# A change to a kernel

A Trainium2 kernel in raw Bass. Each change is traced through the code before it is run; then its result is given, and at the end why.

## The inputs

The reference program's inputs, by name, type and shape:

~~~text
x: float32 [4096, 128]
adj: float32 [4096, 4096]
L0_gnn_W: float32 [128, 128]
L0_gnn_b: float32 [128]
L1_gnn_W_msg: float32 [128, 128]
L1_gnn_b_msg: float32 [128]
L1_gnn_W_ih: float32 [384, 128]
L1_gnn_W_hh: float32 [384, 128]
L1_gnn_b_ih: float32 [384]
L1_gnn_b_hh: float32 [384]
L2_gnn_W_in: float32 [128, 128]
L2_gnn_W_out: float32 [128, 128]
L3_gnn_t: float32 [1]
L3_gnn_alpha: float32 [1]
L3_gnn_W: float32 [128, 128]
L3_gnn_b: float32 [128]
~~~

## The kernel

This version passes the check below.

~~~python
import concourse.bass as bass
from concourse import mybir
from contextlib import ExitStack
N = 4096
F = 128
P = 128
GC = 1024
NG = N // GC
GB = GC // P
NB = N // P
JB = 2
VU = GC // (JB * P)
NU = NB // JB
BANK = 512
CH = GC // BANK
CB = BANK // P
RAW = 4
SPLIT = 3
EPS = 1e-5
L0, L1, L2, L2T, L3 = range(5)
LAYER = [0, 1, 2, 2, 3]
SWEEP_ORDER = ("0R " * NU + "1R " * 6 + "10 1R " * VU + "1R " * 2 + "20 2R " * VU + "30 21 2R " * VU
               + "31 3R " * VU + "32 " * VU)
def sweep():
    rest = {i: [(j, k) for j in range(i, NG) for k in range(VU)] for i in range(NG)}
    shared = {(i, j): list(range(VU)) for i in range(NG) for j in range(i)}
    out = []
    for row, what in SWEEP_ORDER.split():
        i = int(row)
        if what == "R":
            out.append((i, *rest[i].pop(0), [], "rows"))
        else:
            out.append((i, int(what), shared[i, int(what)].pop(0), [L0], "rows"))
    return out
def visits():
    out = []
    out += [(2, 2, [L0], "cols"), (3, 3, [L0], "cols"), (2, 3, [L0], "cols"),
            (1, 1, [L0], "cols"), (1, 3, [L0, L1], "cols"), (1, 2, [L0, L1], "cols"),
            (0, 3, [L0, L1], "cols"), (0, 2, [L0, L1], "cols"), (0, 1, [L0, L1], "cols"), (0, 0, [L0], "cols")]
    out += [(3, 2, [L1], "cols"), (2, 1, [L1], "cols"), (0, 0, [L1], ""), (2, 3, [L1], ""), (1, 1, [L1], ""),
            (1, 0, [L1], "cols"), (2, 2, [L1], ""), (2, 0, [L1, L2], "cols"),
            (3, 0, [L1, L2], "cols"), (3, 3, [L1], ""), (3, 1, [L1, L2], "cols")]
    out += [(g, j, [L2T], "") for g, j in ((3, 0), (3, 1), (3, 2), (2, 0), (2, 1), (3, 3), (2, 2))]
    out += [(3, 2, [L2], ""), (3, 3, [L2], ""), (2, 3, [L2T], ""), (2, 1, [L2], ""), (2, 2, [L2], ""), (2, 3, [L2, L3], "")]
    out += [(1, j, [L2T], "") for j in range(NG)] + [(1, 3, [L2, L3], ""), (1, 2, [L2, L3], ""),
                                                     (1, 0, [L2], ""), (1, 1, [L2], "")]
    out += [(0, j, [L2T], "") for j in range(NG)] + [(0, 3, [L2, L3], ""), (0, 2, [L2, L3], ""),
                                                     (0, 1, [L2, L3], ""), (0, 0, [L2], "")]
    out += [(g, j, [L3], "") for g, j in ((3, 3), (3, 2), (3, 1), (1, 1), (3, 0), (1, 0), (0, 0),
                                          (2, 1), (2, 2), (2, 0))]
    return out
VISITS = visits()
SWEEP = len(sweep())
LOADS = sweep() + [(g, j, k, products, sums) for g, j, products, sums in VISITS for k in range(VU)]
UNITS = len(LOADS)
ALL = sorted((g, j, k) for g in range(NG) for j in range(NG) for k in range(VU))
for _p in (L0, L1, L2, L2T, L3):
    assert sorted((g, j, k) for g, j, k, ps, _ in LOADS if _p in ps) == ALL
for _kind in ("rows", "cols"):
    assert sorted((g, j, k) for g, j, k, _, sums in LOADS if sums == _kind) == ALL
COLUMNS_DONE = 1 + max(unit for unit, load in enumerate(LOADS) if load[4] == "cols")
ROW_END = [1 + max(u for u in range(SWEEP) if LOADS[u][0] == g) for g in range(NG)]
REST = [[u for u in range(SWEEP) if LOADS[u][0] == g and not LOADS[u][3]] for g in range(NG)]
REST_END = [units[-1] + 1 for units in REST]
def shared_before(g, unit):
    return sum(load[0] == g and bool(load[3]) for load in LOADS[:unit])
PASS_ENDS = [SWEEP] + [SWEEP + VU * visits for visits in (10, 21, len(VISITS) - 10, len(VISITS))]
SAVED_AFTER = {(L1, 3, 2)}
class Run:
    def __init__(self, p, g, first):
        self.p, self.g, self.first, self.last = p, g, first, first
    @property
    def closed(self):
        return self.last + 1
def runs():
    out, open_run = [], {}
    for v, (g, j, k, products, _) in enumerate(LOADS):
        stage = sum(v >= end for end in PASS_ENDS)
        for p in products:
            if (p, g, stage) not in open_run:
                open_run[p, g, stage] = Run(p, g, v)
                out.append(open_run[p, g, stage])
            open_run[p, g, stage].last = v
            if (p, g, j) in SAVED_AFTER and k == VU - 1:
                del open_run[p, g, stage]
    for r in out:
        same = [s for s in out if (s.p, s.g) == (r.p, r.g)]
        r.final = r is same[-1]
        r.has_partial = r.final and len(same) > 1
    freed = [-1, -1]
    before = [None, None]
    for v in range(UNITS):
        for r in [r for r in out if r.first == v]:
            r.bank = min((0, 1), key=lambda b: freed[b])
            assert freed[r.bank] < v
            r.before = before[r.bank]
            before[r.bank], freed[r.bank] = r, r.last
    return out
RUNS = runs()
TURN_AT, PROJECT_AT = {L0: -1, L1: 1, L3: -1}, {L0: 3, L2: 2, L2T: 2, L3: 3}
MSG_AT, GATES_AT, MIX_AT = 2, (4, 6), 11
TAKE_AT, SCALE_AT, HIGH_AT = 2, {L2: 5, L2T: 5, L3: 6}, {L0: 7, L1: 16, L2: 12}
ACT_NORM_AT = {L1: (16, 16), L2: (10, 11)}
ACT_MSG_AT, ACT_GATES_AT, ACT_NEW_AT = 4, (6, 9), (7, 10)
OWN_AT, ADD_OWN_AT = {L0: -2, L1: 1, L3: -2}, (3, 1)
RESIDUAL_AT = {L0: 5, L1: 13, L2: 6, L2T: 6, L3: 7}
STATS_AT, NORM_AT, LOW_AT = {L0: (5, 5), L1: (13, 14), L2: (7, 8)}, {L0: 6, L1: 15, L2: 9}, {L0: 8, L1: 17, L2: 13}
DVE_NEW_AT, DVE_MIX_AT = (6, 9), (8, 11)
ROW_STATS_AT, ROW_NORM_AT = -6, -5
ROW_COPY_AT, ROW_SPREAD_AT = (2, 2, 2, 1), (2, 2, 2, 1)
ROW_SAVE_AT, ROW_HIGH_AT, ROW_LOW_AT = (4, 4, 4, 2), (5, 5, 5, 3), (6, 6, 6, 4)
BIAS_AT = [SWEEP + at for at in (26, 24, -2, 3)]
SPAN = {L0: 4, L1: 11, L2: 4, L2T: 4, L3: 4}
TAIL = 19
class Epilogue:
    def __init__(self, run, start):
        self.run, self.p, self.g, self.start = run, run.p, run.g, start
        run.epilogue = self
def epilogues():
    out, free = [], 0
    for r in sorted((r for r in RUNS if r.final), key=lambda r: (r.last, r.p)):
        out.append(Epilogue(r, max(r.closed, free)))
        free = out[-1].start + SPAN[r.p]
    return out
EPILOGUES = epilogues()
def shifts_before(k):
    return sum(NORM_OF[LAYER[e.p] + 1, e.g] < k for e in EPILOGUES if e.p in ACT_NORMED)
def before(e, products):
    return sum(x.p in products for x in EPILOGUES[:EPILOGUES.index(e)])
PROJ = (L0, L2, L2T, L3)
SELF = (L0, L1, L3)
ACT_SCALED = (L2, L2T, L3)
ACT_NORMED = (L1, L2)
NORM = (L0, L1, L2)
NORM_OF = {(0, g): g for g in range(NG)}
for _e in EPILOGUES:
    if _e.p in NORM:
        NORM_OF[LAYER[_e.p] + 1, _e.g] = NG + before(_e, NORM)
SPLIT_NO = {}
for _u in range(UNITS):
    if LOADS[_u][3]:
        SPLIT_NO[_u] = len(SPLIT_NO)
def splits_before(unit):
    return sum(u < unit for u in SPLIT_NO)
def takes(on_vector):
    out = {}
    for r in sorted(RUNS, key=lambda r: (take_unit(r), r.last, not r.final, r.p)):
        if r.has_partial == on_vector:
            out[r] = len(out)
    return out
def take_unit(r):
    return (r.epilogue.start if r.final and r.p != L1 else r.closed) + TAKE_AT
ACT_TAKES, DVE_TAKES = takes(False), takes(True)
W0, WMSG, WIH, WHH, WIN, WOUT, W3 = 0, 1, 2, 5, 8, 9, 10
NPAR = 11
WEIGHT = {L0: W0, L2: WIN, L2T: WOUT, L3: W3}
BR0, BR3 = 0, 1
BMSG, BIH, BHH = 0, 1, 4
NCOL = 7
def build_gnn(nc, x_in, a_rows, a_cols, params, rows, alpha, out):
    F32, F32R = mybir.dt.float32, mybir.dt.float32r
    ACT = mybir.ActivationFunctionType
    ALU = mybir.AluOpType
    AX = mybir.AxisListType
    ctx = ExitStack()
    with ctx:
        def sb(name, shape, dt=F32):
            return ctx.enter_context(nc.sbuf_tensor(name, shape, dt))
        def sem(name):
            return ctx.enter_context(nc.semaphore(name))
        raw = sb("raw", [P, RAW, JB * GC])
        a_high = sb("a_high", [P, SPLIT, JB * GC], F32R)
        a_low = sb("a_low", [P, SPLIT, JB * GC], F32R)
        x = sb("x", [P, NB, F])
        h_high = [sb(f"h_high{i}", [P, NB, F], F32R) for i in range(2)]
        h_low = [sb(f"h_low{i}", [P, NB, F], F32R) for i in range(2)]
        partial = [sb(f"partial{i}", [P, GC]) for i in range(NG)]
        par = sb("par", [P, NPAR * P + NCOL])
        cols = par[:, NPAR * P:]
        brow = sb("brow", [P, 2, F])
        alpha_col = sb("alpha_col", [P, 1])
        ybuf = sb("ybuf", [P, 2 * GC])
        y = ybuf[:, 0:GC]
        hsT = ybuf[:, GC:2 * GC]
        work = sb("work", [P, 2 * GC])
        tn = work[:, 0:GC]
        upd = work[:, GC:2 * GC]
        rrow = work[0:1, GC:2 * GC]
        msgT = y
        gate_r = sb("gate_r", [P, BANK])[:, :]
        gate_z, new_n = (upd[:, i * BANK:(i + 1) * BANK] for i in range(2))
        ident = sb("ident", [P, P])
        ones = sb("ones", [P, P])
        ones_r = sb("ones_r", [P, P], F32R)
        rsum = sb("rsum", [P, NB])
        csum = sb("csum", [P, NB])
        cpart = sb("cpart", [P, NG, NB])
        scale = {p: sb(f"scale{p}", [P, NB]) for p in PROJ}
        flag = sb("flag", [P, 2, NB])
        gbias = sb("gbias", [P, 2])
        one_m_a = sb("one_m_a", [P, 1])
        stats = sb("stats", [P, GB, 6])
        mv = sb("mv", [P, GB, 2])
        veps = sb("veps", [P, GB])
        rstd = sb("rstd", [P, GB])
        shift = sb("shift", [P, GB])
        mhalf = sb("mhalf", [P, GB])
        dplus = sb("dplus", [P, GB])
        dgrp = sb("dgrp", [P, GB])
        acc = ctx.enter_context(nc.psum_tensor("acc", [P, 2, GC], F32))
        E = ctx.enter_context(nc.psum_tensor("E", [P, 4, BANK], F32))
        def bank(i):
            return E[:, i, :]
        def banks(i):
            return E[:, i:i + 2, :].rearrange("p a b -> p (a b)")
        def row_bank(g):
            return 2 * (g % 2)
        def w(i):
            return par[:, bass.ts(i, P)]
        def group(t, g):
            return t[:, g * GB:(g + 1) * GB, :]
        halves = [range(GB // 2), range(GB // 2, GB)]
        def blocks(flat):
            return flat.rearrange("p (b f) -> p b f", f=F)
        def partial_of(p, g):
            return partial[g - 2 if p == L2 else g]
        x_loaded = sem("x_loaded")
        params_in = sem("params_in")
        rows_in = sem("rows_in")
        consts = sem("consts")
        rounded = sem("rounded")
        landed = [sem(f"landed{i}") for i in range(RAW)]
        act_unit = sem("act_unit")
        dve_unit = sem("dve_unit")
        pe_unit = sem("pe_unit")
        act_take = sem("act_take")
        dve_take = sem("dve_take")
        rows_folded = sem("rows_folded")
        row_done = sem("row_done")
        row_copied = sem("row_copied")
        row_spread = sem("row_spread")
        rows_saved = sem("rows_saved")
        d_ready = sem("d_ready")
        small = sem("small")
        degrees_done = sem("degrees_done")
        stats_done = sem("stats_done")
        moments = sem("moments")
        var_ready = sem("var_ready")
        rstd_ready = sem("rstd_ready")
        weighted = sem("weighted")
        shift_ready = sem("shift_ready")
        normed = sem("normed")
        high_ready = sem("high_ready")
        h_ready = sem("h_ready")
        bias_added = sem("bias_added")
        own_ready = sem("own_ready")
        self_turned = sem("self_turned")
        self_added = sem("self_added")
        selfT_ready = sem("selfT_ready")
        projected = sem("projected")
        scaled = sem("scaled")
        biased = sem("biased")
        x_new = sem("x_new")
        msg_done = sem("msg_done")
        msg_ready = sem("msg_ready")
        gates_done = sem("gates_done")
        r_ready = sem("r_ready")
        z_ready = sem("z_ready")
        reset_done = sem("reset_done")
        new_sum = sem("new_sum")
        n_ready = sem("n_ready")
        mixing = sem("mixing")
        mixed = sem("mixed")
        mix_turned = sem("mix_turned")
        x_gru = sem("x_gru")
        stored = sem("stored")
        def wait(eng, semaphore, count):
            if count > 0:
                eng.wait_ge(semaphore, count)
        def sum_taken(eng, run):
            if run.has_partial:
                wait(eng, dve_take, DVE_TAKES[run] + 1)
            else:
                wait(eng, act_take, ACT_TAKES[run] + 1)
        def first_run(p, g):
            return next(r for r in RUNS if (r.p, r.g) == (p, g))
        def final_run(p, g):
            return next(r for r in RUNS if (r.p, r.g) == (p, g) and r.final)
        def partial_free(eng, r):
            if r.p == L1 and not r.has_partial and (r.g > 0 or r.final):
                if r.g > 0:
                    sum_taken(eng, final_run(L0, r.g))
            elif r.p == L2:
                wait(eng, msg_done, r.g - 2 + 1)
            elif r.p == L3 and r.g == 2:
                wait(eng, msg_done, 3)
            elif r.p == L3:
                sum_taken(eng, final_run(L2, 3 if r.g == 1 else 2))
        def workspace_free(eng, e):
            wait(eng, rows_folded, NG)
            wait(eng, projected, before(e, PROJ))
            wait(eng, mix_turned, before(e, (L1,)))
        block = ctx.enter_context(nc.Block())
        @block.sync
        def _(sp):
            for unit in range(UNITS):
                g, j, k, products, _ = LOADS[unit]
                source = a_cols if products == [L2T] else a_rows
                wait(sp, dve_unit, unit - RAW + 1)
                sp.dma_start(raw[:, unit % RAW, :], source[g * NU + j * VU + k])\
                    .then_inc(landed[unit % RAW], 16)
                if unit == RAW:
                    sp.dma_start(x[:, :, :], x_in.rearrange("(b p) f -> p b f", p=P)).then_inc(x_loaded, 16)
                    sp.dma_start(par[:, :], params).then_inc(params_in, 16)
                    for r in range(2):
                        sp.dma_start(brow[:, r, :], rows[r:r + 1, :].partition_broadcast(P)).then_inc(rows_in, 16)
                    sp.dma_start(alpha_col[:, :], alpha.partition_broadcast(P)).then_inc(rows_in, 16)
            for e in EPILOGUES:
                if e.p == L3:
                    sp.wait_ge(x_new, before(e, PROJ) + 1)
                    sp.dma_start(out.rearrange("(b p) f -> p b f", p=P)[:, e.g * GB:(e.g + 1) * GB, :],
                                 group(x, e.g)).then_inc(stored, 16)
            sp.wait_ge(stored, 16 * NG)
        @block.gpsimd
        def _(pool):
            nc.gpsimd.memset(ones[:, :], 1.0).then_inc(consts, 1)
            nc.gpsimd.memset(mhalf[:, :], -0.5).then_inc(consts, 1)
            nc.gpsimd.memset(ident[:, :], 0.0).then_inc(consts, 1)
            pool.wait_ge(consts, 3)
            nc.gpsimd.affine_select(out=ident[:, :], in_=ident[:, :], compare_op=ALU.not_equal, fill=1.0,
                                    base=0, pattern=[[-1, P]], channel_multiplier=1).then_inc(consts, 1)
            def reciprocal_std(k):
                pool.wait_ge(var_ready, k + 1)
                nc.gpsimd.tensor_tensor(rstd[:, :], veps[:, :], mhalf[:, :], ALU.pow).then_inc(rstd_ready, 1)
            for g in range(NG):
                reciprocal_std(g)
                pool.wait_ge(rows_saved, g + 1)
                nc.gpsimd.tensor_tensor(dgrp[:, :], dplus[:, :], mhalf[:, :], ALU.pow).then_inc(d_ready, 1)
            with pool.Fori(NG, len(NORM_OF)) as k:
                reciprocal_std(k)
        @block.scalar
        def _(act):
            act.wait_ge(consts, 4)
            nc.scalar.copy(ones_r[:, :], ones[:, :]).then_inc(rounded, 1)
            def normalize(k, g, half):
                act.wait_ge(shift_ready, shifts_before(k) + 1)
                wait(act, h_ready, k)
                for b in halves[half]:
                    last = nc.scalar.activation(tn[:, bass.ts(b, F)], x[:, g * GB + b, :], ACT.Relu,
                                                scale=rstd[:, b:b + 1], bias=shift[:, b:b + 1])
                if half == 1:
                    last.then_inc(normed, 1)
            def high_part(k, layer, g):
                act.wait_ge(normed, k + 1)
                nc.scalar.activation(group(h_high[layer % 2], g), blocks(tn), ACT.Relu).then_inc(high_ready, 1)
            def weight(g):
                act.wait_ge(normed, g + 1)
                act.wait_ge(d_ready, g + 1)
                for b in range(GB):
                    last = nc.scalar.activation(tn[:, bass.ts(b, F)], tn[:, bass.ts(b, F)], ACT.Relu,
                                                scale=dgrp[:, b:b + 1])
                last.then_inc(weighted, 1)
                act.wait_ge(weighted, g + 1)
            def take(r):
                act.wait_ge(pe_unit, splits_before(r.closed))
                if r.final and r.p != L1:
                    workspace_free(act, r.epilogue)
                    target = hsT if r.p == L2 else y
                else:
                    partial_free(act, r)
                    target = partial_of(r.p, r.g)[:, :]
                if r.p == L3:
                    nc.scalar.activation(target, acc[:, r.bank, :], ACT.Copy, scale=alpha_col[:, 0:1])\
                        .then_inc(act_take, 1)
                else:
                    nc.scalar.copy(target, acc[:, r.bank, :]).then_inc(act_take, 1)
            def take_self(e):
                act.wait_ge(self_turned, before(e, SELF) + 1)
                workspace_free(act, e)
                nc.scalar.copy(hsT, banks(2)).then_inc(selfT_ready, 1)
            def scale_projection(e):
                act.wait_ge(projected, before(e, PROJ) + 1)
                wait(act, x_new, before(e, PROJ))
                act.wait_ge(degrees_done, 2 if e.p == L2T else 1)
                for b in range(GB):
                    last = nc.scalar.activation(upd[:, bass.ts(b, F)], bank(b // CB)[:, bass.ts(b % CB, P)], ACT.Copy,
                                                scale=scale[e.p][:, e.g * GB + b:e.g * GB + b + 1])
                last.then_inc(scaled, 1)
            def message(e):
                act.wait_ge(msg_done, before(e, (L1,)) + 1)
                wait(act, projected, before(e, PROJ))
                nc.scalar.activation(msgT, banks(0), ACT.Relu, bias=cols[:, BMSG:BMSG + 1]).then_inc(msg_ready, 1)
            def gates(q):
                act.wait_ge(gates_done, q + 1)
                wait(act, mixed, q)
                nc.scalar.activation(gate_r, bank(2), ACT.Sigmoid, bias=gbias[:, 0:1]).then_inc(r_ready, 1)
                nc.scalar.activation(gate_z, bank(3), ACT.Sigmoid, bias=gbias[:, 1:2]).then_inc(z_ready, 1)
            def new_state(q):
                act.wait_ge(new_sum, q + 1)
                nc.scalar.activation(new_n, new_n, ACT.Tanh, bias=cols[:, BIH + 2:BIH + 3]).then_inc(n_ready, 1)
            def epilogue(e, at):
                if at == TAKE_AT and e.p == L1:
                    take_self(e)
                if e.p in ACT_SCALED and at == SCALE_AT[e.p]:
                    scale_projection(e)
                if e.p == L1:
                    if at == ACT_MSG_AT:
                        message(e)
                    for c in range(CH):
                        q = CH * before(e, (L1,)) + c
                        if at == ACT_GATES_AT[c]:
                            gates(q)
                        if at == ACT_NEW_AT[c]:
                            new_state(q)
                if e.p in ACT_NORMED:
                    for half in range(2):
                        if at == ACT_NORM_AT[e.p][half]:
                            normalize(NG + before(e, NORM), e.g, half)
                if e.p in NORM and at == HIGH_AT[e.p]:
                    high_part(NG + before(e, NORM), LAYER[e.p] + 1, e.g)
            for unit in range(UNITS + TAIL):
                for e in EPILOGUES:
                    epilogue(e, unit - e.start)
                for r in ACT_TAKES:
                    if take_unit(r) == unit:
                        take(r)
                for g in range(NG):
                    if unit == ROW_END[g] + ROW_HIGH_AT[g]:
                        weight(g)
                        high_part(g, 0, g)
                if unit not in SPLIT_NO:
                    continue
                _, j, k, _, sums = LOADS[unit]
                s = SPLIT_NO[unit]
                act.wait_ge(landed[unit % RAW], 16 * (unit // RAW + 1))
                wait(act, pe_unit, s - SPLIT + 1)
                if sums == "cols":
                    for jb in range(JB):
                        b = j * GB + k * JB + jb
                        last = nc.scalar.activation(a_high[:, s % SPLIT, bass.ts(jb, GC)],
                                                    raw[:, unit % RAW, bass.ts(jb, GC)], ACT.Copy,
                                                    accum_out=cpart[:, LOADS[unit][0], b:b + 1])
                    last.then_inc(act_unit, 1)
                else:
                    nc.scalar.copy(a_high[:, s % SPLIT, :], raw[:, unit % RAW, :]).then_inc(act_unit, 1)
        @block.vector
        def _(dve):
            done = [0]
            def step(ins):
                done[0] += 1
                ins.then_inc(small, 1)
                dve.wait_ge(small, done[0])
            def statistics(k, g, half):
                wait(dve, h_ready, k)
                for b in halves[half]:
                    last = nc.vector.bn_stats(stats[:, b, :], x[:, g * GB + b, :])
                if half == 0:
                    return
                last.then_inc(stats_done, 1)
                dve.wait_ge(stats_done, k + 1)
                for b in range(GB):
                    last = nc.vector.bn_aggr(mv[:, b, :], stats[:, b, :])
                last.then_inc(moments, 1)
                dve.wait_ge(moments, k + 1)
                nc.vector.tensor_scalar(veps[:, :], mv[:, :, 1], EPS, None, ALU.add).then_inc(var_ready, 1)
            def normalize(k, g):
                dve.wait_ge(rstd_ready, k + 1)
                for b in range(GB):
                    last = nc.vector.tensor_scalar(tn[:, bass.ts(b, F)], x[:, g * GB + b, :], mv[:, b, 0:1],
                                                   rstd[:, b:b + 1], ALU.subtract, ALU.mult)
                last.then_inc(normed, 1)
            def mean_shift(k):
                dve.wait_ge(rstd_ready, k + 1)
                nc.vector.scalar_tensor_tensor(out=shift[:, :], in0=mv[:, :, 0], scalar=-1.0, in1=rstd[:, :],
                                               op0=ALU.mult, op1=ALU.mult).then_inc(shift_ready, 1)
            def low_part(k, layer, g):
                dve.wait_ge(high_ready, k + 1)
                nc.vector.scalar_tensor_tensor(out=group(h_low[layer % 2], g), in0=blocks(tn), scalar=0.0,
                                               in1=group(h_high[layer % 2], g).bitcast(F32),
                                               op0=ALU.max, op1=ALU.subtract).then_inc(h_ready, 1)
            def own(e):
                layer = LAYER[e.p] % 2
                dve.wait_ge(h_ready, NORM_OF[LAYER[e.p], e.g] + 1)
                wait(dve, self_turned, before(e, SELF))
                wait(dve, mixed, CH * before(e, (L1,)))
                if e.p == L3:
                    wait(dve, projected, before(e, (L0, L2, L2T)))
                nc.vector.tensor_tensor(blocks(hsT if e.p == L3 else upd), group(h_high[layer], e.g).bitcast(F32),
                                        group(h_low[layer], e.g).bitcast(F32), ALU.add).then_inc(own_ready, 1)
            def add_own(e):
                dve.wait_ge(self_turned, before(e, SELF) + 1)
                if e.run.has_partial:
                    dve.wait_ge(act_take, ACT_TAKES[first_run(e.p, e.g)] + 1)
                    target = partial_of(e.p, e.g)[:, :]
                else:
                    sum_taken(dve, e.run)
                    target = y
                if e.p == L3:
                    ins = nc.vector.scalar_tensor_tensor(out=target, in0=banks(2), scalar=one_m_a[:, 0:1], in1=target,
                                                         op0=ALU.mult, op1=ALU.add)
                else:
                    ins = nc.vector.tensor_tensor(target, target, banks(2), ALU.add)
                ins.then_inc(self_added, 1)
            def take(r):
                dve.wait_ge(pe_unit, splits_before(r.closed))
                if r.p == L1:
                    target = partial[r.g][:, :]
                else:
                    workspace_free(dve, r.epilogue)
                    target = hsT if r.p == L2 else y
                dve.wait_ge(act_take, ACT_TAKES[first_run(r.p, r.g)] + 1)
                if r.p in (L0, L3):
                    dve.wait_ge(self_added, before(r.epilogue, (L0, L3)) + 1)
                if r.p == L3:
                    nc.vector.scalar_tensor_tensor(out=target, in0=acc[:, r.bank, :], scalar=alpha_col[:, 0:1],
                                                   in1=partial_of(r.p, r.g)[:, :], op0=ALU.mult, op1=ALU.add)\
                        .then_inc(dve_take, 1)
                else:
                    nc.vector.tensor_tensor(target, acc[:, r.bank, :], partial_of(r.p, r.g)[:, :], ALU.add)\
                        .then_inc(dve_take, 1)
            def degrees():
                dve.wait_ge(rows_in, 48)
                dve.wait_ge(params_in, 16)
                a = alpha_col[:, 0:1]
                step(nc.vector.tensor_tensor(gbias[:, :], cols[:, BIH:BIH + 2], cols[:, BHH:BHH + 2], ALU.add))
                step(nc.vector.tensor_scalar(one_m_a[:, :], a, -1.0, 1.0, ALU.mult, ALU.add))
                deg, sc = scale[L3], scale[L3]
                step(nc.vector.tensor_scalar(deg[:, :], rsum[:, :], a, one_m_a[:, 0:1], ALU.mult, ALU.add))
                step(nc.vector.tensor_scalar(flag[:, 1, :], deg[:, :], 0.0, None, ALU.is_equal))
                step(nc.vector.tensor_tensor(flag[:, 0, :], deg[:, :], flag[:, 1, :], ALU.add))
                step(nc.vector.reciprocal(deg[:, :], flag[:, 0, :]))
                step(nc.vector.tensor_scalar(flag[:, 1, :], flag[:, 1, :], -1.0, 1.0, ALU.mult, ALU.add))
                step(nc.vector.tensor_tensor(sc[:, :], deg[:, :], flag[:, 1, :], ALU.mult))
                guarded_reciprocal(rsum, scale[L2])
            def guarded_reciprocal(deg, sc):
                step(nc.vector.tensor_scalar(flag[:, 0, :], deg[:, :], 0.0, None, ALU.is_gt))
                step(nc.vector.tensor_scalar(flag[:, 1, :], flag[:, 0, :], -1.0, 1.0, ALU.mult, ALU.add))
                step(nc.vector.tensor_tensor(flag[:, 0, :], flag[:, 0, :], deg[:, :], ALU.mult))
                step(nc.vector.tensor_tensor(flag[:, 0, :], flag[:, 0, :], flag[:, 1, :], ALU.add))
                nc.vector.reciprocal(sc[:, :], flag[:, 0, :]).then_inc(degrees_done, 1)
            def column_degrees():
                dve.wait_ge(act_unit, splits_before(COLUMNS_DONE))
                dve.wait_ge(degrees_done, 1)
                step(nc.vector.tensor_reduce(csum[:, :], cpart[:, :, :].rearrange("p g b -> p b g"), AX.X, ALU.add))
                guarded_reciprocal(csum, scale[L2T])
            def sweep_steps(g, at):
                if at == ROW_STATS_AT:
                    if g == 0:
                        dve.wait_ge(x_loaded, 16)
                    statistics(g, g, 0)
                    statistics(g, g, 1)
                if at == ROW_NORM_AT:
                    normalize(g, g)
                if at == ROW_COPY_AT[g]:
                    dve.wait_ge(rows_folded, g + 1)
                    if REST_END[g] < ROW_END[g]:
                        dve.wait_ge(row_done, 1)
                    nc.vector.tensor_copy(rrow, E[0:1, row_bank(g):row_bank(g) + 2, :]
                                          .rearrange("p a b -> p (a b)")).then_inc(row_copied, 1)
                if at == ROW_SAVE_AT[g]:
                    dve.wait_ge(row_spread, g + 1)
                    sums = bank(row_bank(g))[:, 0:GB]
                    nc.vector.tensor_copy(rsum[:, bass.ts(g, GB)], sums)
                    nc.vector.tensor_scalar(dplus[:, :], sums, 1.0, None, ALU.add).then_inc(rows_saved, 1)
                if at == ROW_LOW_AT[g]:
                    low_part(g, 0, g)
                    nc.vector.tensor_copy(scale[L0][:, bass.ts(g, GB)], dgrp[:, :])
            def add_bias(g):
                dve.wait_ge(rows_in, 48)
                nc.vector.tensor_tensor(group(x, g), group(x, g),
                                        brow[:, BR0, :].unsqueeze(1).to_broadcast([P, GB, F]), ALU.add)\
                    .then_inc(bias_added, 1)
            def residual(e):
                v = before(e, PROJ)
                xg = group(x, e.g)
                if e.p in ACT_SCALED:
                    dve.wait_ge(scaled, before(e, ACT_SCALED) + 1)
                else:
                    dve.wait_ge(projected, v + 1)
                if e.p == L0:
                    dve.wait_ge(bias_added, sum(at <= BIAS_AT[e.g] for at in BIAS_AT))
                    for b in range(GB):
                        last = nc.vector.scalar_tensor_tensor(
                            out=xg[:, b, :], in0=bank(b // CB)[:, bass.ts(b % CB, P)],
                            scalar=scale[L0][:, e.g * GB + b:e.g * GB + b + 1], in1=xg[:, b, :],
                            op0=ALU.mult, op1=ALU.add)
                elif e.p == L3:
                    nc.vector.tensor_tensor(blocks(upd), blocks(upd),
                                            brow[:, BR3, :].unsqueeze(1).to_broadcast([P, GB, F]), ALU.add)\
                        .then_inc(biased, 1)
                    dve.wait_ge(biased, before(e, (L3,)) + 1)
                    last = nc.vector.scalar_tensor_tensor(out=xg, in0=blocks(upd), scalar=0.0, in1=xg,
                                                          op0=ALU.max, op1=ALU.add)
                else:
                    last = nc.vector.tensor_tensor(xg, xg, blocks(upd), ALU.add)
                last.then_inc(x_new, 1)
                dve.wait_ge(x_new, v + 1)
            def new_state(q):
                dve.wait_ge(r_ready, q + 1)
                nc.vector.scalar_tensor_tensor(out=new_n, in0=bank(0), scalar=cols[:, BHH + 2:BHH + 3], in1=gate_r,
                                               op0=ALU.add, op1=ALU.mult).then_inc(reset_done, 1)
                dve.wait_ge(reset_done, q + 1)
                nc.vector.tensor_tensor(new_n, new_n, bank(1), ALU.add).then_inc(new_sum, 1)
            def mix(q, c):
                dve.wait_ge(n_ready, q + 1)
                nc.vector.tensor_tensor(gate_r, hsT[:, bass.ts(c, BANK)], new_n, ALU.subtract).then_inc(mixing, 1)
                dve.wait_ge(mixing, 2 * q + 1)
                nc.vector.tensor_tensor(gate_r, gate_r, gate_z, ALU.mult).then_inc(mixing, 1)
                dve.wait_ge(mixing, 2 * q + 2)
                nc.vector.tensor_tensor(hsT[:, bass.ts(c, BANK)], gate_r, new_n, ALU.add).then_inc(mixed, 1)
            def gru_residual(e):
                dve.wait_ge(mix_turned, before(e, (L1,)) + 1)
                nc.vector.tensor_tensor(group(x, e.g), group(x, e.g), blocks(banks(2)), ALU.add).then_inc(x_gru, 1)
            def epilogue(e, at):
                if e.p in SELF and at == OWN_AT[e.p]:
                    own(e)
                if e.p in (L0, L3) and at == ADD_OWN_AT[e.run.has_partial]:
                    add_own(e)
                if e.p in PROJ and at == RESIDUAL_AT[e.p]:
                    residual(e)
                if e.p == L1:
                    for c in range(CH):
                        q = CH * before(e, (L1,)) + c
                        if at == DVE_NEW_AT[c]:
                            new_state(q)
                        if at == DVE_MIX_AT[c]:
                            mix(q, c)
                    if at == RESIDUAL_AT[L1]:
                        gru_residual(e)
                if e.p in NORM:
                    k = NG + before(e, NORM)
                    for half in range(2):
                        if at == STATS_AT[e.p][half]:
                            if e.p == L1:
                                dve.wait_ge(x_gru, before(e, (L1,)) + 1)
                            statistics(k, e.g, half)
                    if at == NORM_AT[e.p]:
                        if e.p in ACT_NORMED:
                            mean_shift(k)
                        else:
                            normalize(k, e.g)
                    if at == LOW_AT[e.p]:
                        low_part(k, LAYER[e.p] + 1, e.g)
            for unit in range(UNITS + TAIL):
                for e in EPILOGUES:
                    epilogue(e, unit - e.start)
                for r in DVE_TAKES:
                    if take_unit(r) == unit:
                        take(r)
                for g in range(NG):
                    sweep_steps(g, unit - ROW_END[g])
                    if unit == BIAS_AT[g]:
                        add_bias(g)
                if unit == SWEEP + 22:
                    degrees()
                if unit == COLUMNS_DONE + SPLIT:
                    column_degrees()
                if unit >= UNITS:
                    continue
                products = LOADS[unit][3]
                new = raw[:, unit % RAW, :]
                dve.wait_ge(landed[unit % RAW], 16 * (unit // RAW + 1))
                if products:
                    s = SPLIT_NO[unit]
                    dve.wait_ge(act_unit, s + 1)
                    wait(dve, pe_unit, s - SPLIT + 1)
                    nc.vector.tensor_tensor(a_low[:, s % SPLIT, :], new, a_high[:, s % SPLIT, :].bitcast(F32),
                                            ALU.subtract).then_inc(dve_unit, 1)
                elif unit == REST[LOADS[unit][0]][0]:
                    wait(dve, rows_folded, LOADS[unit][0])
                    nc.vector.tensor_copy(ybuf[:, :], new).then_inc(dve_unit, 1)
                else:
                    dve.wait_ge(dve_unit, unit)
                    nc.vector.tensor_tensor(ybuf[:, :], ybuf[:, :], new, ALU.add).then_inc(dve_unit, 1)
        @block.tensor
        def _(pe):
            pe.wait_ge(consts, 4)
            pe.wait_ge(rounded, 1)
            def fold_rows(g):
                pe.wait_ge(dve_unit, REST_END[g])
                wait(pe, rows_saved, g - 1)
                alone = shared_before(g, REST_END[g]) == 0
                for c in range(CH):
                    for jb in range(JB):
                        last = nc.tensor.matmul(bank(row_bank(g) + c), ones[:, :], ybuf[:, jb * GC + c * BANK:jb * GC + (c + 1) * BANK],
                                                start=alone and jb == 0,
                                                stop=REST_END[g] == ROW_END[g] and jb == JB - 1)
                last.then_inc(rows_folded, 1)
            def spread_rows(g):
                pe.wait_ge(row_copied, g + 1)
                for b in range(GB):
                    last = nc.tensor.matmul(bank(row_bank(g))[:, b:b + 1], rrow[:, bass.ts(b, P)], ones[0:1, 0:1],
                                            start=True, stop=True)
                last.then_inc(row_spread, 1)
            def turn_self(e):
                pe.wait_ge(rows_saved, NG)
                pe.wait_ge(own_ready, before(e, SELF) + 1)
                wait(pe, selfT_ready, before(e, (L1,)))
                wait(pe, self_added, before(e, (L0, L3)))
                wait(pe, z_ready, CH * before(e, (L1,)))
                wait(pe, x_gru, before(e, (L1,)))
                source = hsT if e.p == L3 else upd
                for b in range(GB):
                    last = nc.tensor.transpose(bank(2 + b // CB)[:, bass.ts(b % CB, P)], source[:, bass.ts(b, P)],
                                               ident[:, :])
                last.then_inc(self_turned, 1)
            def project(e):
                sum_taken(pe, e.run)
                wait(pe, x_new, before(e, PROJ))
                wait(pe, new_sum, CH * before(e, (L1,)))
                pe.wait_ge(rows_saved, NG)
                if e.p in (L0, L3):
                    pe.wait_ge(self_added, before(e, (L0, L3)) + 1)
                source = hsT if e.p == L2 else y
                for b in range(GB):
                    last = nc.tensor.matmul(bank(b // CB)[:, bass.ts(b % CB, P)], source[:, bass.ts(b, P)],
                                            w(WEIGHT[e.p]), start=True, stop=True)
                last.then_inc(projected, 1)
            def message(e):
                sum_taken(pe, e.run)
                pe.wait_ge(x_new, before(e, PROJ))
                wait(pe, new_sum, CH * before(e, (L1,)))
                for c in range(CH):
                    last = nc.tensor.matmul(bank(c), w(WMSG), partial[e.g][:, bass.ts(c, BANK)], start=True, stop=True)
                last.then_inc(msg_done, 1)
            def gates(e, q, c):
                m, h = msgT[:, bass.ts(c, BANK)], hsT[:, bass.ts(c, BANK)]
                pe.wait_ge(selfT_ready, before(e, (L1,)) + 1)
                if c > 0:
                    pe.wait_ge(z_ready, q)
                for i in range(2):
                    nc.tensor.matmul(bank(2 + i), w(WHH + i), h, start=True, stop=False)
                pe.wait_ge(msg_ready, before(e, (L1,)) + 1)
                for i in range(2):
                    nc.tensor.matmul(bank(2 + i), w(WIH + i), m, start=False, stop=True)
                if c > 0:
                    pe.wait_ge(new_sum, q)
                nc.tensor.matmul(bank(0), w(WHH + 2), h, start=True, stop=True)
                nc.tensor.matmul(bank(1), w(WIH + 2), m, start=True, stop=True).then_inc(gates_done, 1)
            def turn_mix(e):
                pe.wait_ge(mixed, CH * (before(e, (L1,)) + 1))
                for b in range(GB):
                    last = nc.tensor.transpose(bank(2 + b // CB)[:, bass.ts(b % CB, P)], hsT[:, bass.ts(b, P)],
                                               ident[:, :])
                last.then_inc(mix_turned, 1)
            def epilogue(e, at):
                if e.p in SELF and at == TURN_AT[e.p]:
                    turn_self(e)
                if e.p in PROJ and at == PROJECT_AT[e.p]:
                    project(e)
                if e.p == L1:
                    if at == MSG_AT:
                        message(e)
                    for c in range(CH):
                        if at == GATES_AT[c]:
                            gates(e, CH * before(e, (L1,)) + c, c)
                    if at == MIX_AT:
                        turn_mix(e)
            def multiply(unit):
                g, j, k, products, sums = LOADS[unit]
                s = SPLIT_NO[unit]
                slot = s % SPLIT
                mine = [r for r in RUNS if r.p in products and r.g == g and r.first <= unit <= r.last]
                pe.wait_ge(act_unit, s + 1)
                def column(jb, c):
                    return slice(jb * GC + c * BANK, jb * GC + (c + 1) * BANK)
                for r in mine:
                    if k == 0:
                        pe.wait_ge(h_ready, NORM_OF[LAYER[r.p], j] + 1)
                    if unit == r.first and r.before is not None:
                        sum_taken(pe, r.before)
                    high, low = h_high[LAYER[r.p] % 2], h_low[LAYER[r.p] % 2]
                    for jb in range(JB):
                        b = j * GB + k * JB + jb
                        for part in (high, low):
                            for c in range(CH):
                                nc.tensor.matmul(acc[:, r.bank, bass.ts(c, BANK)], part[:, b, :],
                                                 a_high[:, slot, column(jb, c)],
                                                 start=unit == r.first and jb == 0 and part is high,
                                                 stop=False)
                last_of_row = sums == "rows" and unit == ROW_END[g] - 1
                if sums == "rows":
                    first_of_row = shared_before(g, unit) == 0
                    if first_of_row:
                        wait(pe, rows_saved, g - 1)
                    for jb in range(JB):
                        for c in range(CH):
                            nc.tensor.matmul(bank(row_bank(g) + c), ones_r[:, :], a_high[:, slot, column(jb, c)],
                                             start=first_of_row and jb == 0, stop=False)
                pe.wait_ge(dve_unit, unit + 1)
                if sums == "rows":
                    for jb in range(JB):
                        for c in range(CH):
                            last = nc.tensor.matmul(bank(row_bank(g) + c), ones_r[:, :], a_low[:, slot, column(jb, c)],
                                                    start=False, stop=last_of_row and jb == JB - 1)
                    if last_of_row:
                        last.then_inc(row_done, 1)
                for r in mine:
                    for jb in range(JB):
                        b = j * GB + k * JB + jb
                        for c in range(CH):
                            last = nc.tensor.matmul(acc[:, r.bank, bass.ts(c, BANK)],
                                                    h_high[LAYER[r.p] % 2][:, b, :], a_low[:, slot, column(jb, c)],
                                                    start=False, stop=unit == r.last and jb == JB - 1)
                last.then_inc(pe_unit, 1)
            for unit in range(UNITS + TAIL):
                for g in range(NG):
                    if unit == REST_END[g]:
                        fold_rows(g)
                    if unit == ROW_END[g] + ROW_SPREAD_AT[g]:
                        spread_rows(g)
                if unit == SWEEP:
                    pe.wait_ge(params_in, 16)
                for e in EPILOGUES:
                    epilogue(e, unit - e.start)
                if unit in SPLIT_NO:
                    multiply(unit)
def kernel(**inputs):
    import numpy as np
    import concourse.bacc as bacc
    from concourse.bass_utils import run_bass_kernel_spmd
    def tiles(a):
        return np.ascontiguousarray(
            a.reshape(NU, JB, P, NG, GC).transpose(3, 0, 2, 1, 4).reshape(NG * NU, P, JB * GC))
    a = {k: np.asarray(v) for k, v in inputs.items()}
    params = np.concatenate([
        a["L0_gnn_W"].T, a["L1_gnn_W_msg"].T, a["L1_gnn_W_ih"].T, a["L1_gnn_W_hh"].T, a["L2_gnn_W_in"],
        a["L2_gnn_W_out"], a["L3_gnn_W"].T, a["L1_gnn_b_msg"][:, None], a["L1_gnn_b_ih"].reshape(3, F).T,
        a["L1_gnn_b_hh"].reshape(3, F).T], axis=1)
    arrays = {
        "x_in": np.ascontiguousarray(a["x"]), "a_rows": tiles(a["adj"].T), "a_cols": tiles(a["adj"]),
        "params": np.ascontiguousarray(params), "rows": np.stack([a["L0_gnn_b"], a["L3_gnn_b"]]),
        "alpha": a["L3_gnn_alpha"].reshape(1, 1),
    }
    nc = bacc.Bacc("TRN2", target_bir_lowering=False, num_devices=1)
    f32 = mybir.dt.float32
    aps = {k: nc.dram_tensor(k, v.shape, f32, kind="ExternalInput").ap() for k, v in arrays.items()}
    out = nc.dram_tensor("out", (N, F), f32, kind="ExternalOutput").ap()
    build_gnn(nc, out=out, **aps)
    r = run_bass_kernel_spmd(nc, [arrays], core_ids=[0])
    return r.results[0]["out"]
~~~

## The check

Each version is built for the chip and then run in the instruction-level simulator with its race detector on. The run must end, and the outputs must be finite and agree with the reference within bounds. A version can fail by a data race, a semaphore race, a deadlock, NaN or inf, wrong values, a read of memory that it has not written, or a refusal by the build. The simulator fills memory that was never written with NaN and refuses most reads of bytes that still belong to an earlier tile.

## Change 1, to the kernel above

~~~diff
--- before.py
+++ after.py
@@ -19,7 +19,7 @@
 EPS = 1e-5
 L0, L1, L2, L2T, L3 = range(5)
 LAYER = [0, 1, 2, 2, 3]
-SWEEP_ORDER = ("0R " * NU + "1R " * 6 + "10 1R " * VU + "1R " * 2 + "20 2R " * VU + "30 21 2R " * VU
+SWEEP_ORDER = ("0R " * NU + "1R " * 6 + "10 1R " * VU + "1R " * 2 + "20 30 2R " * VU + "21 2R " * VU
                + "31 3R " * VU + "32 " * VU)
 def sweep():
     rest = {i: [(j, k) for j in range(i, NG) for k in range(VU)] for i in range(NG)}
~~~

### Trace

1. The diff has one hunk, in `SWEEP_ORDER`. `"20 2R " * VU + "30 21 2R " * VU` becomes `"20 30 2R " * VU + "21 2R " * VU`. No engine code changes. What moves is the unit numbers of row 3's shared column 0 (`30`), and with them SPLIT slots, the row banks in `E`, the acc banks of the runs, and the points that derive from `LOADS`.

2. Numbers. `VU` = 1024/256 = 4 and `NU` = 16. Row 0 takes units 0–15. Row 1 takes 6 + 8 + 2 = 16 units, 16–31, with `10` at 22, 24, 26, 28. Before, the stretch was 32–39 (`20 2R`) and 40–51 (`30 21 2R`), so the first `30` was unit 40. Now 32–43 hold `20 30 2R` and 44–51 hold `21 2R`. Both stretches have 20 units, so `SWEEP` stays 64. The `30` units become 33, 36, 39, 42.

3. Do the coverage asserts still hold? The tokens are the same multiset, and each `pop(0)` list is consumed in the same order, so `ALL` is matched. `ROW_END` = [16, 32, 52, 64] is unchanged: the last row 2 token is still unit 51, and row 3 ends at 63. `REST_END[2]` is still 52. This closes.

4. Does the acc bank allocation still hold? The L0 run of g=1 is first 22, last 28, bank 0. The g=2 run starts at 32 and takes bank 1 (`freed` -1), last 50. The g=3 run starts at 33; `freed` is [28, 50], so bank 0, and `assert freed[r.bank] < v` reads 28 < 33. Its `before` is the g=1 run, which is not final, so `sum_taken` waits on `act_take`. That take sits at closed + 2 = 31 on ScalarE and needs `pe_unit` ≥ 4, which the four `10` units give. It precedes unit 33 on ScalarE, so PE's wait is met.

5. Inputs of unit 33: `SPLIT_NO` is 0–3 for `10`, 4 for unit 32, 5 for unit 33. `act_unit` ≥ 6 needs ScalarE to pass `pe_unit` ≥ 3, already reached. With k = 0 the wait on `h_ready` ≥ 1 needs `low_part` of group 0, at DVE unit 16 + 6 = 22. These close too.

6. Row bank: `row_bank(g)` is `2 * (g % 2)`, so rows 1 and 3 both use banks 2 and 3. Is row 1 finished with them at unit 33? In `multiply(33)`, `sums == "rows"` and `shared_before(3, 33) == 0`, so `first_of_row` is true, and PE executes `wait(pe, rows_saved, g - 1)`, which is `rows_saved` ≥ 2. Overwriting is therefore guarded, and the question becomes who raises the count.

7. `rows_saved` rises only in `sweep_steps` on DVE. The second increment is g=1 at `ROW_SAVE_AT[1]` = 4, unit 36, after `dve.wait_ge(row_spread, g + 1)`, that is `row_spread` ≥ 2. `row_spread` is raised by PE in `spread_rows(1)` at `unit == ROW_END[g] + ROW_SPREAD_AT[g]` = 32 + 2 = 34.

8. PE's program runs unit 33's body, including `multiply(33)`, before the loop reaches 34. Its wait stands in front of `spread_rows(1)` in the same instruction stream. PE waits for `rows_saved` 2; DVE waits at unit 36 for `row_spread` 2; PE cannot issue it. In the earlier order the first `30` was unit 40, six units after the spread at 34, so the cycle did not exist.

9. Can DVE get round it? At unit 34 it passes `rows_folded` ≥ 2 (`fold_rows(1)` ran at PE unit 32; `REST_END[1]` equals `ROW_END[1]`, so no `row_done` wait) and raises `row_copied`. Unit 35 needs `pe_unit` ≥ 4, met. At the head of unit 36 it stops. Nothing else increments `rows_saved` or `row_spread`. The Trainium skill's overview says each engine has its own instruction stream and synchronizes only through semaphores, so no other engine supplies the missing increment.

10. Row 2's counterpart: its first shared unit is 32 and waits `rows_saved` ≥ 1; row 0 spreads at 18 and is saved at 20. That wait is met, so unit 33 is the first stall. The stalled `rows_saved` also holds GpSimd at g=1 and ScalarE's `weight(1)` at unit 37.

11. Weighing: bank and acc reuse stay guarded, so no race or wrong value precedes the stall. The cycle PE unit 33 → DVE unit 36 → PE unit 34 holds on every timing. The forecast is a deadlock early in the sweep.

Verdict before the run: it deadlocks (chance of passing: 2 in 100).

### Result

The version deadlocked.

~~~text
DeadlockException: Deadlock detected!
simulate(): machine quiescent with 55 timeline(s) still parked — deadlock:
  core 0 I-134: parked on SemWait { wait: SyncWait { sync_type: semaphore, id: 110, ant_name: Some("dve_unit"), wait_mode: sem_ge_imm, wait_value: Some(37), wait_reg: None }, receive_overhead_ns: 0 }
  core 0 I-2199: parked on SemWait { wait: SyncWait { sync_type: semaphore, id: 117, ant_name: Some("row_spread"), wait_mode: sem_ge_imm, wait_value: Some(2), wait_reg: None }, receive_overhead_ns: 7 }
  core 0 I-4179: parked on SemWait { wait: SyncWait { sync_type: semaphore, id: 118, ant_name: Some("rows_saved"), wait_mode: sem_ge_imm, wait_value: Some(2), wait_reg: None }, receive_overhead_ns: 29 }
[cut]
~~~

## Trying a fix

Step 8 found this cycle. I-2199 is DVE's `row_spread` 2 wait and I-4179 PE's `rows_saved` 2 wait in `multiply(33)`. I-134 is SP's load of unit 40, `dve_unit` 40 - 4 + 1 = 37. `spread_rows(1)` must precede `multiply(33)`.

~~~diff
--- before.py
+++ after.py
@@ -108,5 +108,5 @@
 DVE_NEW_AT, DVE_MIX_AT = (6, 9), (8, 11)
 ROW_STATS_AT, ROW_NORM_AT = -6, -5
-ROW_COPY_AT, ROW_SPREAD_AT = (2, 2, 2, 1), (2, 2, 2, 1)
+ROW_COPY_AT, ROW_SPREAD_AT = (2, 2, 2, 1), (2, 1, 2, 1)
 ROW_SAVE_AT, ROW_HIGH_AT, ROW_LOW_AT = (4, 4, 4, 2), (5, 5, 5, 3), (6, 6, 6, 4)
 BIAS_AT = [SWEEP + at for at in (26, 24, -2, 3)]
~~~

PE now runs `spread_rows(1)` at unit 33, ahead of `multiply(33)`. DVE reaches its copy at 34 and its save at 36 with `pe_unit` 4, already met, so both counts arrive. Its body at 36 needs 5, which unit 32 gives. ScalarE reaches 37 likewise. Bank reuse keeps its waits. The risk is a second fault from the earlier row 3 accumulation, but acc banks and `h_ready` counts recount cleanly. Chance of passing: 93 in 100.

The patched version passed the check.

The pass confirms that PE reaches `multiply(33)` past its bank guard once `spread_rows(1)` is issued at unit 33; the patched version was not run on a chip. The patch cures the fault: the guard stays and all of the `30` move is kept. It gives up slack on PE, which now waits at unit 33 for vector's copy at 34 and then for its save at 36. No other place needs mending.

## Why change 1 failed

The rule follows from the code's program order and semaphores: an engine must not wait for a count whose increment depends on an instruction that stands later in its own stream. The same guard stands in the kernel above. There the first `30` was unit 40, after the spread at 34, so PE had issued what vector needed. A chip would hang too (not run): the Trainium skill's page on debugging hangs lists an unsatisfiable set of semaphore waits as a cause.

The trace in hindsight. Steps 6 to 8 decide the case and hold: the bank guard in `multiply(33)`, the count raised by vector at unit 36, and PE's wait "in front of `spread_rows(1)` in the same instruction stream". Step 1 is partly wrong about what moves: `row_bank` depends on `g` alone and the runs get the same acc banks as before, while units of row 2 (`20`, `21` and `2R`) move along with `30`. The verdict does not rest on it. Recounted: `30` at 33, 36, 39, 42, and split number 5 at unit 33. Step 9's claim that vector stops at the head of unit 36 agrees with the printed waits. Steps 4 and 5 are borne out as well: with only the spread moved to unit 33, the patched version passed, so neither the acc bank nor the inputs of unit 33 held a second fault.

To carry over. When a reordering of work brings forward the first use of a bank shared with an earlier row, find the wait that guards the bank and check that every instruction of the waiting engine that is needed to raise its count stands before that wait, and that the other engines can reach theirs without anything that stands behind it.
